# A change to a kernel

A Trainium2 kernel in raw Bass. Each change is traced through the code before it is run; then its result is given, and at the end why.

## The inputs

The reference program's inputs, by name, type and shape:

~~~text
L0_attn_x: float32 [8, 512, 128]
L0_attn_W_DKV: float32 [128, 32]
L0_attn_W_UK: float32 [32, 128]
L0_attn_W_UV: float32 [32, 128]
L0_attn_W_UQ: float32 [128, 128]
L0_attn_W_O: float32 [128, 128]
L0_ffn_w_gate: float32 [352, 128]
L0_ffn_w_up: float32 [352, 128]
L0_ffn_w_down: float32 [128, 352]
L1_attn_qkv_w: float32 [384, 128]
L1_attn_qkv_b: float32 [384]
L1_attn_out_w: float32 [128, 128]
L1_attn_out_b: float32 [128]
L1_attn_decay_alpha: float32 [16]
L1_ffn_Wg: float32 [128, 32]
L1_ffn_W1: float32 [32, 128, 128]
L1_ffn_b1: float32 [32, 128]
L1_ffn_W2: float32 [32, 128, 128]
L1_ffn_b2: float32 [32, 128]
~~~

## The kernel

This version passes the check below. Parts that the changes do not touch are left out, as marked.

~~~python
from contextlib import ExitStack
import numpy as np
import concourse.bass as bass
from concourse import mybir
F32 = mybir.dt.float32
BF16 = mybir.dt.bfloat16
I32 = mybir.dt.int32
ALU = mybir.AluOpType
ACT = mybir.ActivationFunctionType
AX = mybir.AxisListType.X
P = 128
D = 128
SEQS = 8
T = 512
NT = T // P
TILES = SEQS * NT
HEADS = 16
# ... lines 18 to 22 left out
EXPERTS = 32
SLOT_TILES = 96
HALF = HEADS // 2
GROUP = 4
STEP_GROUPS = 3
# ... lines 28 to 37 stand in the diff
K_PARTS = (0, 1, 2, 0, 1, 0)
PRODUCT_ROWS = len(Q_PARTS) * HD
# ... lines 40 to 60 left out
def value_groups(layer):
    units = score_units(layer)[1]
# ... lines 63 to 78 left out
def script(k):
# ... lines 80 to 84 left out
    side = []
# ... lines 86 to 100 left out
    if routed_sequence(k) is not None:
        side += [("R", 0), ("R", 1), ("R", 2), ("R", 3), ("RN", 0), ("R", 4)]
        if routed_sequence(k) == SEQS - 1:
# ... lines 104 to 111 stand in the diff
    n_slots = max(len(units_a), 1)
    next_a = 0
# ... lines 114 to 139 left out
class Counts:
# ... lines 141 to 144 left out
    def at(self, k):
        return self.c[k]
MISC = ("PJ", "PN", "V", "MT", "OT", "ONT", "WO", "EX", "EH", "EY", "XT", "LG", "RN", "TE", "CT", "CB")
class Net:
    def __init__(self, nc, ins, out):
        self.nc, self.ins, self.out = nc, ins, out
        self.ctx = ExitStack()
    def sb(self, name, shape, dt=F32, ctx=None):
        return (ctx or self.ctx).enter_context(self.nc.sbuf_tensor(name, shape, dt))
    def pb(self, name, shape, dt=F32, ctx=None):
        return (ctx or self.ctx).enter_context(self.nc.psum_tensor(name, shape, dt))
    def sem(self, name, ctx=None):
        return (ctx or self.ctx).enter_context(self.nc.semaphore(name))
    def dram(self, name, shape, dt=F32):
        return self.nc.dram_tensor(name, shape, dt, kind="Internal").ap()
def load_constants(n, f):
    nc, I = n.nc, n.ins
    n.x = n.sb("x", [P, TILES, D])
    n.ident = n.sb("ident", [P, P])
# ... lines 164 to 168 left out
    n.zeros = n.sb("zeros", [P, T])
    n.ones_b = n.sb("ones_b", [P, P], BF16)
    n.upper = n.sb("upper", [P, P], BF16)
    n.xnT_dram = n.dram("xnT_dram", (SEQS, D, T))
# ... lines 173 to 181 stand in the diff
    n.memset_sem = n.sem("ones_set")
    n.Q = n.sb("Q", [ROWS, 4, HALF, T], BF16)
# ... lines 184 to 188 left out
    A = HEADS + 1
# ... lines 190 to 195 left out
    w_zeroed, w_loaded = n.sem("w_zeroed", f), n.sem("w_loaded", f)
    with ExitStack() as k, nc.Block() as block:
# ... lines 198 to 213 left out
        def _(sp):
            sp.dma_start(raw[:, 0:1], I["alpha_rows"]).then_inc(loaded, 16)
            sp.dma_start(raw[:, 1:A], I["alpha_all"]).then_inc(loaded, 16)
            sp.dma_start(pat[:], I["c_qpat"]).then_inc(loaded, 16)
            sp.dma_start(n.ident[:], I["c_ident"]).then_inc(n.x_sem, 16)
            for s in range(4):
                sp.dma_start(n.x[:, 8 * s:8 * s + 8, :], x_v[:, 8 * s:8 * s + 8, :]).then_inc(n.x_sem, 16)
# ... lines 221 to 225 left out
            for s, name in enumerate(("L0_ffn_w_gate", "L0_ffn_w_up")):
                for q in range(FFC):
                    m = P if q < 2 else rem
# ... lines 229 to 238 stand in the diff
                             (n.dist, "c_dist"), (n.upper, "c_upper")):
                pool.dma_start(dst[:], I[src]).then_inc(n.const_sem, 16)
        @block.vector
        def _(dve):
# ... lines 243 to 250 left out
            def then(ins):
                nonlocal step
                ins.then_inc(v, 1)
                step += 1
                dve.wait_ge(v, step)
# ... lines 256 to 277 left out
def quant_scales(dve, v, am, sc, rs, sem, base):
    dve.tensor_reduce(am, v, AX, ALU.max, apply_absolute_value=True).then_inc(sem, 1)
    dve.wait_ge(sem, base + 1)
    dve.tensor_scalar(sc, am, 1.0 / 6.0, 1e-12, ALU.mult, ALU.max).then_inc(sem, 1)
    dve.wait_ge(sem, base + 2)
    dve.reciprocal(rs, sc).then_inc(sem, 1)
def quant_grid(dve, v, rs, x, unit, sem, base):
    dve.wait_ge(sem, base + 3)
    dve.tensor_tensor(blocks(x), blocks(v), bc(rs, BLK), ALU.mult).then_inc(sem, 1)
    dve.wait_ge(sem, base + 4)
    dve.tensor_scalar(unit.bitcast(I32), x.bitcast(I32), EXPONENT, None, ALU.bitwise_and).then_inc(sem, 1)
    dve.wait_ge(sem, base + 5)
    dve.tensor_scalar(unit, unit, 1.0, ROUND_HALVES, ALU.max, ALU.mult).then_inc(sem, 1)
    dve.wait_ge(sem, base + 6)
    dve.tensor_tensor(x, x, unit, ALU.add).then_inc(sem, 1)
# ... lines 293 to 391 left out
def ffn(n):
    nc = n.nc
    HW = NT * FF
    with ExitStack() as c:
# ... lines 396 to 418 left out
        slots_zeroed = n.sem("slots_zeroed", c)
        rem = FF - 2 * P
        with nc.Block() as block:
# ... lines 422 to 430 stand in the diff
                        sp.wait_ge(S["xn_kept"], b + 1)
                        sp.dma_start(n.xnT_dram[bass.ds(b, 1)].rearrange("o d t -> d (o t)"),
                                     xnT[:, p, :]).then_inc(stored[p], 16)
# ... lines 434 to 440 stand in the diff
                    base = QUANT_STEPS * b
# ... lines 442 to 445 left out
                def scale(w, b, p, turned):
# ... lines 447 to 449 left out
                    dve.tensor_tensor(blocks(buf[w + "t"][:, p]), blocks(buf[w + "n"][:]),
                                      bc(buf[w + "sc"][:], BLK), ALU.mult).then_inc(S[w + "_q"], 1)
                def sx(b, p):
                    if not (isinstance(b, int) and b < 2):
                        dve.wait_ge(S["xn_turned"], b - 1)
                    for i in range(NT):
                        tile = b * NT + i
                        dve.tensor_scalar(buf["xv"][:, p, i * D:(i + 1) * D],
                                          n.x[:, bass.ds(tile, 1), :].rearrange("p o k -> p (o k)"),
                                          n.mean[:, bass.ds(tile, 1)], n.rstd[:, bass.ds(tile, 1)],
                                          ALU.subtract, ALU.mult).then_inc(S["normed"], 1)
# ... lines 461 to 468 left out
                def multiply(b, p, tiles):
                    for i in tiles:
                        dve.wait_ge(S["silu"], NT * b + i + 1)
                        dve.tensor_tensor(buf["hv"][:, p, i * FF:(i + 1) * FF], ps_u[:, i % 2, 0:FF],
                                          silu[:, i % 2, :], ALU.mult).then_inc(S["h_ready"], 1)
# ... lines 474 to 477 left out
                def s10(b, p):
                    dve.wait_ge(S["down"], b + 1)
                    xv = n.x[:, bass.ds(b * NT, NT), :]
                    dve.tensor_tensor(xv, ps_d[:], xv, ALU.add).then_inc(S["added"], 1)
                run_ffn_steps(dve, [(0, sh), (1, sm), (0, sh_rest), (1, sm_rest), (2, sx), (-1, s10)])
                dve.wait_ge(S["added"], SEQS)
# ... lines 484 to 565 left out
def load_attention_weights(n, sp, layer):
# ... lines 567 to 581 left out
    for dst, src in loads:
        sp.dma_start(dst, src).then_inc(n.aw_loaded[layer], 16)
# ... lines 584 to 597 left out
def attention(n):
    nc, I = n.nc, n.ins
    with ExitStack() as c:
        L = "a_"
# ... lines 602 to 618 left out
        psM = n.pb(L + "psM", [P, T], ctx=c)
        scr = n.dram(L + "stack", (2, 2, HEADS, PRODUCT_ROWS, T), BF16)
        a_ready = n.sem(L + "scores_for_max_ready", c)
        a_free = n.sem(L + "maxima_taken", c)
# ... lines 623 to 626 left out
        misc_free = n.sem(L + "misc_read", c)
# ... lines 628 to 636 left out
        xn1 = n.sb("xn1", [P, NT, D], ctx=c)
        xnT1 = n.sb("xnT1", [P, T], ctx=c)
        stats = n.sb("ln_stats", [P, NT, 6], ctx=c)
# ... lines 640 to 646 stand in the diff
            return Counts([sum(x[0] in kinds for x in scripts[k]) for k in range(STEPS)])
        nA, nB, nM, nO = counts("A"), counts("B"), counts(*MISC), counts("OC")
# ... lines 649 to 654 left out
        def misc_index(k, pos):
            return nM.at(k) + sum(x[0] in MISC for x in scripts[k][:pos])
        def find_misc(k, what):
            return misc_index(k, scripts[k].index(what))
# ... lines 659 to 661 left out
            return 32 * loads(half) + (16 if layer_of(half) == 1 else 0)
# ... lines 663 to 689 stand in the diff
                                         "slots_ready", "tile_experts_ready"))
# ... lines 691 to 704 stand in the diff
                def load_xnT(b):
                    src = n.xnT_dram if b < SEQS else n.xnT1_dram
                    sp.dma_start(xnT[:, b % 2, :], src[b % SEQS:b % SEQS + 1].rearrange("o d t -> d (o t)")
# ... lines 708 to 732 left out
                def load_weights(e, first_tile):
                    for t in range(GROUP):
                        x = sp.value_load(n.tile_expert[0:1, first_tile + t:first_tile + t + 1], min_val=0, max_val=EXPERTS - 1)
                        sp.dma_start(ew[:, e, t, :], I["expert_w"][bass.ds(x, 1)].rearrange("o d h -> d (o h)")
# ... lines 737 to 742 stand in the diff
                    if k == 0:
                        load_xnT(1)
                    for pos, (what, arg) in enumerate(scripts[k]):
# ... lines 746 to 754 left out
                        elif what == "MT":
                            sp.wait_ge(misc_free, misc_index(k, pos) + 1)
# ... lines 757 to 760 left out
                            if k % 2 == 0 and k // 2 + 1 < 2 * SEQS:
                                if k // 2 + 1 >= SEQS:
                                    sp.wait_ge(xnT1_stored, 16 * (k // 2 + 2 - SEQS))
# ... lines 764 to 774 stand in the diff
                            sp.dma_start(n.xnT1_dram[b:b + 1].rearrange("o d t -> d (o t)"), xnT1[:]).then_inc(xnT1_stored, 16)
                    if k + 2 < HALVES:
                        if k >= 2:
                            sp.wait_ge(b_ready, nB.at(k + 1))
# ... lines 779 to 781 left out
                        if LAYER_HALVES <= k + 2 < LAYER_HALVES + 4:
                            load_bias_rows(k + 2)
# ... lines 784 to 797 stand in the diff
                    step(k)
                sp.wait_ge(misc_free, nM.at(STEPS))
                store_x(SEQS - 1, SEQS)
                sp.wait_ge(out_stored, 16 * SEQS)
            @block.tensor
            def _(pe):
# ... lines 804 to 809 left out
                def step(k):
                    t = k % 2
                    for pos, (what, arg) in enumerate(scripts[k]):
                        if what in MISC:
                            idx = misc_index(k, pos)
                            if idx:
                                pe.wait_ge(misc_free, idx)
# ... lines 817 to 843 left out
                        elif what == "MT":
                            pe.wait_ge(max_split, 4 * nMT.at(k) + 4)
# ... lines 846 to 859 left out
                        elif what == "RN":
# ... lines 861 to 866 left out
                            for i in range(NT):
                                m = pe.matmul(psM[:, NT * E:(NT + 1) * E], n.ones_b[:], flat[:, i * E:(i + 1) * E],
                                              start=(i == 0), stop=(i == NT - 1))
# ... lines 870 to 876 stand in the diff
                                pe.wait_ge(combined, SEQS)
                            for i in range(NT):
                                m = pe.transpose(psM[0:E, i * P:(i + 1) * P], combine[:, arg * NT + i, :], n.ident[:])
                            m.then_inc(misc_ready, 1)
                        elif what == "CB":
                            for i in range(NT):
                                m = pe.matmul(psM[:, i * D:(i + 1) * D], ct[:, i * P:(i + 1) * P], n.b2[:], start=True, stop=True)
                            m.then_inc(misc_ready, 1)
# ... lines 885 to 891 stand in the diff
                            for i in range(GROUP):
                                m = pe.matmul(psM[:, i * P:(i + 1) * P], ew[:, arg, i, 0:D], xT[:, arg, i * P:(i + 1) * P],
# ... lines 894 to 900 left out
                        elif what == "A":
# ... lines 902 to 908 left out
                            if u >= 2:
                                pe.wait_ge(a_free, u - 1)
# ... lines 911 to 935 left out
                        elif what == "PV":
                            layer = layer_of(k - 2)
                            members = value_groups(layer)[arg]
                            if arg == 0 and nO.at(k):
                                pe.wait_ge(o_copied, nO.at(k))
                            pe.wait_ge(p_ready, nB.at(k) + members[-1] + 1)
# ... lines 942 to 972 left out
            def _(act):
                def project(k, pos, b, arg):
                    layer = b // SEQS
                    act.wait_ge(misc_ready, misc_index(k, pos) + 1)
                    if arg == "C":
                        act.activation(ckv[:, b % 2, :], psM[0:LATENT, :], ACT.Copy).then_inc(misc_free, 1)
# ... lines 979 to 989 left out
                    act.activation(parts[:, s, 0, :], psM[:], f, bias=bias, scale=scale).then_inc(misc_free, 1)
                def step(k):
# ... lines 992 to 995 left out
                    for pos, (what, arg) in enumerate(scripts[k]):
                        if what in ("PJ", "PN"):
                            project(k, pos, 0 if what == "PJ" else k // 2 + 1, arg)
                        elif what == "MT":
                            act.wait_ge(misc_ready, misc_index(k, pos) + 1)
                            if k > 2:
                                act.wait_ge(max_loaded[(k - 3) % 4], 48 * loads(k - 3))
                            act.activation(mparts[:, (k - 1) % 2, :], psM[0:3 * HALF, :], ACT.Copy).then_inc(misc_free, 1)
# ... lines 1004 to 1012 left out
                        elif what == "OC":
                            act.wait_ge(pv_done, nPV.at(k + 1))
# ... lines 1015 to 1018 left out
                        elif what == "XT":
                            act.wait_ge(misc_ready, misc_index(k, pos) + 1)
                            if finished(k):
                                act.wait_ge(xnT1_stored, 16 * finished(k))
                            act.activation(xnT1[:], psM[:], ACT.Copy).then_inc(misc_free, 1)
# ... lines 1024 to 1026 left out
                        elif what == "R" and arg == 3:
                            act.wait_ge(gap_ready, routed_sequence(k) + 1)
# ... lines 1029 to 1036 stand in the diff
                            act.wait_ge(misc_ready, misc_index(k, pos) + 1)
                            for i in range(GROUP):
                                m = act.activation(hT[:, arg, i * P:(i + 1) * P], psM[:, i * P:(i + 1) * P], ACT.Gelu,
                                                   bias=ew[:, arg, i, 2 * D:2 * D + 1])
                            m.then_inc(misc_free, 1)
                        elif what == "ONT":
                            act.wait_ge(misc_ready, misc_index(k, pos) + 1)
                            act.activation(ONT[:], psM[:], ACT.Copy).then_inc(misc_free, 1)
# ... lines 1045 to 1047 left out
            def _(dve):
                chained = 0
                def then(ins):
                    nonlocal chained
                    ins.then_inc(chain, 1)
                    chained += 1
                    dve.wait_ge(chain, chained)
# ... lines 1055 to 1061 left out
                def route(b, stage):
# ... lines 1063 to 1066 left out
                    if stage == 0:
                        then(dve.tensor_reduce(mx, logits[:], AX, ALU.max))
                        dve.tensor_tensor(pr[:], logits[:], bc(mx, E), ALU.subtract).then_inc(shifted, 1)
# ... lines 1070 to 1077 left out
                    elif stage == 3:
                        find_top(top2, id2, hot_b[1])
                        dve.tensor_tensor(count[:], hot_b[0], hot_b[1], ALU.add).then_inc(count_ready, 1)
                        dve.tensor_tensor(dif, top2, top1, ALU.subtract).then_inc(gap_ready, 1)
                    elif stage == 4:
# ... lines 1083 to 1088 left out
                        dve.tensor_tensor(combine[:, tiles, :], eq[:], pr[:], ALU.add).then_inc(combined, 1)
                def place(stage):
                    if stage == 0:
# ... lines 1092 to 1094 left out
                        then(dve.tensor_copy(ends[0][:], nt[:]))
                        for at, d in enumerate((1, 2, 4, 8, 16)):
# ... lines 1097 to 1103 stand in the diff
                        then(dve.tensor_scalar(first[:], first[:], float(P), None, ALU.mult))
                        then(dve.tensor_tensor(before[:], before[:], first[:].unsqueeze(1).broadcast_to([P, TILES, E]), ALU.add))
                    else:
                        j = stage - 1
# ... lines 1108 to 1120 stand in the diff
                    dve.tensor_tensor(f, f, msplit[:, :, 0, :], ALU.subtract).then_inc(max_split, 1)
                    dve.wait_ge(max_split, base + 2)
# ... lines 1123 to 1125 left out
                def step(k):
                    for pos, (what, arg) in enumerate(scripts[k]):
                        if what == "A":
# ... lines 1129 to 1132 left out
                            dve.wait_ge(a_ready, u + 1)
                            src = psA[:, u % 2, :, 0:w] if T // w == 1 else \
# ... lines 1135 to 1144 stand in the diff
                                dve.wait_ge(misc_ready, find_misc(k - 1, ("MT", 0)) + 1)
                            split_max(maxes[:, (k - 1) % 2], 4 * nMT.at(k))
                        elif what == "LS":
                            b = finished(k)
                            base = 12 * b
                            dve.wait_ge(misc_free, find_misc(k, ("WO", 0)) + 1)
# ... lines 1151 to 1153 left out
                            dve.tensor_tensor(mean[:], stats[:, :, 1], stats[:, :, 4], ALU.add).then_inc(ln_step, 1)
                            dve.tensor_tensor(dm[:], stats[:, :, 1], stats[:, :, 4], ALU.subtract).then_inc(ln_step, 1)
                            dve.tensor_tensor(m2[:], stats[:, :, 2], stats[:, :, 5], ALU.add).then_inc(ln_step, 1)
                            dve.wait_ge(ln_step, base + 7)
                            dve.tensor_scalar(mean[:], mean[:], 0.5, None, ALU.mult).then_inc(ln_step, 1)
                            dve.tensor_tensor(dm[:], dm[:], dm[:], ALU.mult).then_inc(ln_step, 1)
                            dve.wait_ge(ln_step, base + 9)
                            dve.scalar_tensor_tensor(m2[:], dm[:], float(P // 4), m2[:], ALU.mult, ALU.add).then_inc(ln_step, 1)
                            dve.wait_ge(ln_step, base + 10)
                            dve.tensor_scalar(m2[:], m2[:], 1.0 / D, EPS, ALU.mult, ALU.add).then_inc(ln_step, 1)
                        elif what == "LN":
# ... lines 1165 to 1168 left out
                            if b:
                                dve.wait_ge(xn_copied, b)
# ... lines 1171 to 1174 left out
                        elif what == "LG":
                            dve.wait_ge(misc_ready, misc_index(k, pos) + 1)
                            dve.tensor_copy(logits[:], psM[:, 0:NT * E].rearrange("p (i e) -> p i e", e=E)).then_inc(misc_free, 1)
                        elif what == "R":
                            if arg == 0:
                                dve.wait_ge(misc_free, find_misc(k - 1, ("LG", 0)) + 1)
                            route(routed_sequence(k), arg)
                        elif what == "RN":
                            b = routed_sequence(k)
                            dve.wait_ge(misc_ready, misc_index(k, pos) + 1)
# ... lines 1185 to 1187 left out
                            dve.tensor_tensor(run[:], psM[:, NT * E:(NT + 1) * E], run[:], ALU.add).then_inc(misc_free, 1)
                            dve.wait_ge(misc_free, misc_index(k, pos) + 1)
                        elif what == "F":
# ... lines 1191 to 1197 stand in the diff
                            dve.tensor_tensor(xv, psM[:].rearrange("p (i d) -> p i d", d=D), xv, ALU.add).then_inc(misc_free, 1)
                        elif what == "EX":
                            dve.wait_ge(misc_ready, misc_index(k, pos) + 1)
# ... lines 1201 to 1207 stand in the diff
                                dve.wait_ge(pv_done, nPV.at(k))
                            src = psM[:].rearrange("p (i r j d) -> p i r j d", i=NT, r=4, j=4)
                            for r in range(4):
                                m = dve.tensor_copy(V[:, (k // 2) % 2, :, r, :, HD * r:HD * (r + 1)], src[:, :, r])
                            m.then_inc(misc_free, 1)
                        elif what == "OT":
                            dve.wait_ge(misc_ready, misc_index(k, pos) + 1)
                            o = psM[:].rearrange("p (m w) -> p m w", w=32)
                            den, val = 16 * (1 - arg), 16 * arg
                            dve.reciprocal(rden[:, arg], o[:, :, den:den + 2]).then_inc(den_ready, 1)
                            dve.wait_ge(den_ready, ot_index(k, pos) + 1)
# ... lines 1219 to 1223 left out
                            ).then_inc(misc_free, 1)
                        elif what == "WO":
                            dve.wait_ge(misc_ready, misc_index(k, pos) + 1)
                            if k == STEPS - 1:
                                dve.wait_ge(added, 2 * TILES)
# ... lines 1229 to 1238 stand in the diff
                for k in range(STEPS):
                    step(k)
# ... lines 1241 to 1261 stand in the diff
                    pool.tensor_tensor(parts3[1], f, n.zeros[0:f.shape[0], :], ALU.add).then_inc(split_step, 1)
                    pool.wait_ge(split_step, base + 2)
                    pool.tensor_tensor(parts3[2], f, parts3[1], ALU.subtract).then_inc(done, 1)
                def step(k):
                    splits = nQK.at(k)
                    for pos, (what, arg) in enumerate(scripts[k]):
                        if what in ("PJ", "PN") and arg != "C":
                            pool.wait_ge(misc_free, misc_index(k, pos) + 1)
                            s = "QK".index(arg)
                            split(qkf[:, s, :], [parts[:, s, x, :] for x in range(3)], 2 * splits, parts_ready)
                            splits += 1
# ... lines 1273 to 1300 stand in the diff
    n = Net(nc, ins, out)
    with n.ctx:
        n.mean = n.sb("mean", [P, TILES])
        n.rstd = n.sb("rstd", [P, TILES])
        with ExitStack() as f:
            load_constants(n, f)
# ... lines 1307 to 1317 stand in the diff
          'L0_ffn_w_gate', 'L0_ffn_w_up', 'L0_ffn_w_down', 'L1_attn_qkv_w', 'L1_attn_qkv_b',
          'L1_attn_out_w', 'L1_attn_out_b', 'L1_attn_decay_alpha', 'L1_ffn_Wg', 'L1_ffn_W1', 'L1_ffn_b1',
          'L1_ffn_W2', 'L1_ffn_b2']
def const_arrays():
# ... lines 1322 to 1331 left out
    for kt in range(NT):
        sign = np.sign(t // P - kt)
# ... lines 1334 to 1339 stand in the diff
        "c_mask_k": np.where(up.T, NEG, 0).astype(np.float32),
        "c_dist": -np.abs(i[:, None] - i[None, :]).astype(np.float32),
        "c_upper": up.astype(np.float32),
# ... lines 1343 to 1349 stand in the diff
    from concourse.bass_utils import run_bass_kernel_spmd
    a = {k: np.ascontiguousarray(inputs[k]) for k in INPUTS}
# ... lines 1352 to 1360 left out
    ins = {k: nc.dram_tensor("in_" + k, v.shape, mybir.dt.from_np(v.dtype), kind="ExternalInput").ap()
# ... lines 1362 to 1366 left out
~~~

## The check

Each version is built for the chip and then run in the instruction-level simulator with its race detector on. The run must end, and the outputs must be finite and agree with the reference within bounds. A version can fail by a data race, a semaphore race, a deadlock, NaN or inf, wrong values, a read of memory that it has not written, or a refusal by the build. The simulator fills memory that was never written with NaN and refuses most reads of bytes that still belong to an earlier tile.

## Change 1, to the kernel above

~~~diff
--- before.py
+++ after.py
@@ -28,10 +28,11 @@
 LAYER_HALVES = 2 * SEQS
 HALVES = 2 * LAYER_HALVES
 STEPS = HALVES + 2
-EXPERT_STEPS = range(LAYER_HALVES + 6, LAYER_HALVES + 14)
-AFTER = EXPERT_STEPS[-1] + 1
+SCATTER_STEPS = range(LAYER_HALVES + 4, LAYER_HALVES + 8)
+EXPERT_STEPS = range(LAYER_HALVES + 8, LAYER_HALVES + 16)
 assert SLOT_TILES == STEP_GROUPS * GROUP * len(EXPERT_STEPS)
-LOAD_TILES = SLOT_TILES + STEP_GROUPS * GROUP
+ROW = D + 1
+NO_TOKEN = 2 * TILES * P
 EPS = 1e-5
 SCALE = float(1.0 / np.sqrt(np.float32(HD)))
 Q_PARTS = (0, 0, 0, 1, 1, 2)
@@ -104,8 +105,9 @@
             side += [("F", 0), ("TE", 0), ("F", 1), ("F", 2)]
     if k in EXPERT_STEPS:
         side += [(what, e) for what in ("EX", "EH", "EY") for e in range(STEP_GROUPS)]
-    if k in (AFTER, AFTER + 1):
-        side += [(what, b) for b in range(4 * (k - AFTER), 4 * (k - AFTER) + 4) for what in ("CT", "CB")]
+    if k in SCATTER_STEPS[1:3]:
+        first = 4 * (k - SCATTER_STEPS[1])
+        side += [(what, b) for b in range(first, first + 4) for what in ("CT", "CB")]
     done_b = 0
     groups = value_groups(layer_of(k - 2)) if units_b else []
     due = 0
@@ -173,9 +175,10 @@
     n.wg = n.sb("wg", [P, EXPERTS])
     n.b2 = n.sb("b2", [EXPERTS, D])
     n.expert = n.sb("expert", [P, EXPERTS])
-    n.slot_tile = n.sb("slot_tile", [LOAD_TILES, 1])
-    n.xs_dram = n.dram("xs", (LOAD_TILES * P, D))
-    n.ys_dram = n.dram("ys", (SLOT_TILES * P, D))
+    n.slot_tile = n.sb("slot_tile", [SLOT_TILES, 1])
+    n.xs_dram = n.dram("xs", (SLOT_TILES * P, ROW))
+    n.y_dram = n.dram("y", (NO_TOKEN + SLOT_TILES * P, D))
+    n.row_id = n.sb("row_id", [P, 2, TILES], I32)
     n.xnT1_dram = n.dram("xnT1_dram", (SEQS, D, T))
     n.const_sem = n.sem("constants_loaded")
     n.x_sem = n.sem("x_loaded")
@@ -229,10 +232,11 @@
                     sp.dma_start(w[0:m, (s * FFC + q) * D:(s * FFC + q + 1) * D],
                                  I[name][q * P:q * P + m, :]).then_inc(w_loaded, 16)
             sp.dma_start(w[:, 2 * FFC * D:], I["L0_ffn_w_down"]).then_inc(w_loaded, 16)
-            for dst, name in ((n.wg, "L1_ffn_Wg"), (n.b2, "L1_ffn_b2"), (n.expert, "c_expert"), (n.slot_tile, "c_slot_tile")):
+            for dst, name in ((n.wg, "L1_ffn_Wg"), (n.b2, "L1_ffn_b2"), (n.expert, "c_expert"), (n.slot_tile, "c_slot_tile"),
+                              (n.row_id, "c_row_id")):
                 sp.dma_start(dst[:], I[name]).then_inc(n.x_sem, 16)
             sp.wait_ge(w_loaded, 16 * 7)
-            sp.wait_ge(n.x_sem, 16 * 9)
+            sp.wait_ge(n.x_sem, 16 * 10)
         @block.gpsimd
         def _(pool):
             for dst, src in ((n.identb, "c_ident"), (n.mask_q, "c_mask_q"), (n.mask_k, "c_mask_k"),
@@ -422,9 +426,8 @@
             @block.sync
             def _(sp):
                 weights = load_attention_weights(n, sp, 0)
-                for s in range(LOAD_TILES // NT):
-                    sp.dma_start(n.xs_dram[s * NT * P:(s + 1) * NT * P].rearrange("(t p) d -> p t d", p=P),
-                                 n.zeros[:].rearrange("p (t d) -> p t d", d=D)).then_inc(slots_zeroed, 16)
+                for s in range(SLOT_TILES // NT):
+                    sp.dma_start(n.xs_dram[s * T:(s + 1) * T], n.ins["c_no_token"][s * T:(s + 1) * T]).then_inc(slots_zeroed, 16)
                 with sp.Fori(0, SEQS // 2) as g:
                     for p in range(2):
                         b = 2 * g + p
@@ -434,7 +437,7 @@
                 for p in range(2):
                     sp.wait_ge(stored[p], 16 * SEQS // 2)
                 sp.wait_ge(n.aw_loaded[0], weights)
-                sp.wait_ge(slots_zeroed, 16 * (LOAD_TILES // NT))
+                sp.wait_ge(slots_zeroed, 16 * (SLOT_TILES // NT))
             @block.vector
             def _(dve):
                 def quantise(w, b, p):
@@ -640,7 +643,8 @@
         mean, dm, m2, sd, rstd = (n.sb("ln_" + x, [P, NT], ctx=c) for x in ("mean", "dm", "m2", "sd", "rstd"))
         ln_step, sd_ready, xn_ready, xnT1_stored, eyes, bias_scaled, xn_copied = (
             n.sem(x, c) for x in ("ln_step", "sd_ready", "xn_ready", "xnT1_stored", "alpha_eyes", "bias_scaled", "xn_copied"))
-        xn_all = n.slots_flat[:, 0:TILES * D].rearrange("p (t d) -> p t d", d=D)
+        xn_all = n.slots_flat[:, 0:TILES * ROW].rearrange("p (t d) -> p t d", d=ROW)
+        ids = n.slots_flat[:, 0:TILES * ROW].bitcast(I32).rearrange("p (t d) -> p t d", d=ROW)[:, :, D]
         units = [score_units(x) for x in range(2)]
         scripts = [script(k) for k in range(STEPS)]
         def counts(*kinds):
@@ -663,27 +667,30 @@
         def finished(k):
             return (k - 4) // 2 if k % 2 == 0 else 2 * SEQS - 1
         G3 = STEP_GROUPS
-        xs = n.slots_flat[:, 0:G3 * GROUP * D].rearrange("p (e t d) -> p e t d", e=G3, t=GROUP)
+        xs = n.slots_flat[:, 0:G3 * GROUP * ROW].rearrange("p (e t d) -> p e t d", e=G3, t=GROUP)
+        xs_id = n.slots_flat[:, 0:G3 * GROUP * ROW].bitcast(I32).rearrange("p (e t d) -> p e t d", e=G3, t=GROUP)
         wsz = 2 * D + 1
-        w0 = G3 * GROUP * D
+        w0 = G3 * GROUP * ROW
         ew = n.slots_flat[:, w0:w0 + G3 * GROUP * wsz].rearrange("p (e t h) -> p e t h", e=G3, t=GROUP)
         x0 = w0 + G3 * GROUP * wsz
+        assert x0 + G3 * GROUP * P <= n.slots_flat.shape[1]
         xT = n.slots_flat[:, x0:x0 + G3 * GROUP * P].rearrange("p (e t) -> p e t", e=G3)
         hT, ys = xT, xs
-        got = n.slots_flat[:, 0:16 * 2 * D].rearrange("p (s j d) -> p s j d", j=2, d=D)
+        got = n.slots_flat[:, 0:4 * 2 * NT * D].rearrange("p (q j i d) -> p q j i d", q=4, j=2, i=NT)
         E = EXPERTS
         logits, pr, eq = (n.sb("r_" + x, [P, NT, E], ctx=c) for x in ("logits", "pr", "eq"))
         count = n.sb("r_count", [P, NT, E], BF16, ctx=c)
         small = n.sb("r_small", [P, 9, NT], ctx=c)
-        combine, before, work = (n.sb("r_" + x, [P, TILES, E], ctx=c) for x in ("combine", "before", "work"))
+        combine, before = (n.sb("r_" + x, [P, TILES, E], ctx=c) for x in ("combine", "before"))
         slot_sum = n.sb("r_slot_sum", [P, 2, TILES], ctx=c)
-        tail = TILES * D
+        tail = TILES * ROW
         hot = [n.slots_flat[:, tail + j * TILES * E // 2:tail + (j + 1) * TILES * E // 2].bitcast(BF16)
                .rearrange("p (t e) -> p t e", e=E) for j in range(2)]
+        work = n.slots_flat[:, tail + TILES * E:tail + 2 * TILES * E].rearrange("p (t e) -> p t e", e=E)
         run, nt, first = (n.sb("r_" + x, [P, E], ctx=c) for x in ("run", "nt", "first"))
         ends = [n.sb(f"r_ends{j}", [P, E], ctx=c) for j in range(2)]
-        cmp = n.sb("r_cmp", [LOAD_TILES, E], ctx=c)
-        te = n.sb("r_te", [LOAD_TILES, 1], ctx=c)
+        cmp = n.sb("r_cmp", [SLOT_TILES, E], ctx=c)
+        te = n.sb("r_te", [SLOT_TILES, 1], ctx=c)
         ct = n.slots_flat[0:E, tail:tail + T]
         chain, shifted, acted, gap_ready, count_ready, combined, slots_ready, te_ready = (
             n.sem("r_" + x, c) for x in ("chain", "shifted", "acted", "gap_ready", "count_ready", "combined",
@@ -691,14 +698,14 @@
         placed = n.sem("slots_filled", c)
         xs_loaded = [n.sem(f"slots_loaded{e}", c) for e in range(G3)]
         w_loaded = [n.sem(f"expert_loaded{e}", c) for e in range(G3)]
-        ys_stored = [n.sem(f"results_stored{e}", c) for e in range(G3)]
-        gathered = [n.sem(f"gathered{q}", c) for q in range(4)]
+        results_sent = [n.sem(f"results_sent{e}", c) for e in range(G3)]
+        ids_set = n.sem("row_ids_set", c)
+        results_loaded = [n.sem(f"results_loaded{q}", c) for q in range(4)]
         added = n.sem("choices_added", c)
         out_stored = n.sem("out_stored", c)
         out_v = n.out.rearrange("b (i p) d -> p (b i) d", p=P)
         def expert_round(k):
             return k - EXPERT_STEPS[0] + 1
-        ROUTED = 5 + 2 * (SEQS - 1)
         with nc.Block() as block:
             @block.sync
             def _(sp):
@@ -737,6 +744,11 @@
                                      ).then_inc(w_loaded[e], 16)
                 def slot_rows(dram, group):
                     return dram.rearrange("(g t p) d -> g p t d", t=GROUP, p=P)[group]
+                def load_results(b):
+                    for j in range(2):
+                        row = (j * TILES + b * NT) * P
+                        sp.dma_start(got[:, b % 4, j], n.y_dram[row:row + T].rearrange("(i p) d -> p i d", p=P)
+                                     ).then_inc(results_loaded[b % 4], 16)
                 def store_x(b0, b1):
                     sp.dma_start(out_v[:, b0 * NT:b1 * NT, :], n.x[:, b0 * NT:b1 * NT, :]).then_inc(out_stored, 16)
                 def step(k):
@@ -764,11 +776,11 @@
                                 load_xnT(k // 2 + 1)
                         elif what == "EY":
                             group = STEP_GROUPS * (k - EXPERT_STEPS[0]) + arg
-                            sp.wait_ge(misc_free, misc_index(k, pos) + 1)
-                            sp.dma_start(slot_rows(n.ys_dram, group), ys[:, arg]).then_inc(ys_stored[arg], 16)
-                            load_weights(arg, (group + STEP_GROUPS) * GROUP)
-                            sp.wait_ge(ys_stored[arg], 16 * expert_round(k))
-                            sp.dma_start(xs[:, arg], slot_rows(n.xs_dram, group + STEP_GROUPS)).then_inc(xs_loaded[arg], 16)
+                            if k != EXPERT_STEPS[-1]:
+                                sp.wait_ge(misc_free, misc_index(k, pos) + 1)
+                                load_weights(arg, (group + STEP_GROUPS) * GROUP)
+                                sp.wait_ge(results_sent[arg], 16 * GROUP * expert_round(k))
+                                sp.dma_start(xs[:, arg], slot_rows(n.xs_dram, group + STEP_GROUPS)).then_inc(xs_loaded[arg], 16)
                         elif what == "XT":
                             sp.wait_ge(misc_free, misc_index(k, pos) + 1)
                             b = finished(k)
@@ -784,14 +796,20 @@
                     if k == 3:
                         load_attention_weights(n, sp, 1)
                     if k == EXPERT_STEPS[0] - 1:
-                        sp.wait_ge(misc_free, find_misc(ROUTED, ("TE", 0)) + 1)
+                        sp.wait_ge(misc_free, find_misc(SCATTER_STEPS[2], ("CB", SEQS - 1)) + 1)
                         sp.wait_ge(placed, 16 * 2 * TILES)
                         for e in range(STEP_GROUPS):
                             sp.dma_start(xs[:, e], slot_rows(n.xs_dram, e)).then_inc(xs_loaded[e], 16)
                             load_weights(e, e * GROUP)
                     if k == HALVES:
-                        sp.wait_ge(added, 2 * TILES)
-                        for b in range(0, SEQS - 1):
+                        for e in range(STEP_GROUPS):
+                            sp.wait_ge(results_sent[e], 16 * GROUP * len(EXPERT_STEPS))
+                        for b in range(4):
+                            load_results(b)
+                        for b in range(SEQS - 1):
+                            sp.wait_ge(added, 2 * NT * (b + 1))
+                            if b < 4:
+                                load_results(b + 4)
                             store_x(b, b + 1)
                 load_xnT(0)
                 for k in range(STEPS):
@@ -870,7 +888,7 @@
                             m.then_inc(misc_ready, 1)
                         elif what == "TE":
                             pe.wait_ge(te_ready, 1)
-                            pe.matmul(psM[0:1, 0:LOAD_TILES], te[:], n.ident[0:LOAD_TILES, 0:LOAD_TILES],
+                            pe.matmul(psM[0:1, 0:SLOT_TILES], te[:], n.ident[0:SLOT_TILES, 0:SLOT_TILES],
                                       start=True, stop=True).then_inc(misc_ready, 1)
                         elif what == "CT":
                             if arg == 0:
@@ -885,7 +903,7 @@
                         elif what == "EX":
                             pe.wait_ge(xs_loaded[arg], 16 * expert_round(k))
                             for i in range(GROUP):
-                                m = pe.transpose(psM[:, i * P:(i + 1) * P], xs[:, arg, i, :], n.ident[:])
+                                m = pe.transpose(psM[:, i * P:(i + 1) * P], xs[:, arg, i, 0:D], n.ident[:])
                             m.then_inc(misc_ready, 1)
                         elif what == "EH":
                             pe.wait_ge(w_loaded[arg], 16 * GROUP * expert_round(k))
@@ -1029,8 +1047,7 @@
                             act.activation(small[:, 6, :], small[:, 6, :], ACT.Exp).then_inc(acted, 1)
                         elif what == "CT":
                             if arg == 0:
-                                for e in range(STEP_GROUPS):
-                                    act.wait_ge(w_loaded[e], 16 * GROUP * (len(EXPERT_STEPS) + 1))
+                                act.wait_ge(slots_ready, 2)
                             act.wait_ge(misc_ready, misc_index(k, pos) + 1)
                             act.activation(ct, psM[0:E, :], ACT.Copy).then_inc(misc_free, 1)
                         elif what == "EH":
@@ -1097,7 +1114,7 @@
                             src, dst = ends[at % 2], ends[1 - at % 2]
                             dve.tensor_copy(dst[:, 0:d], src[:, 0:d])
                             then(dve.tensor_tensor(dst[:, d:], src[:, d:], src[:, :E - d], ALU.add))
-                        then(dve.tensor_scalar(cmp[:], ends[1][0:LOAD_TILES, :], n.slot_tile[:], None, ALU.is_le))
+                        then(dve.tensor_scalar(cmp[:], ends[1][0:SLOT_TILES, :], n.slot_tile[:], None, ALU.is_le))
                         then(dve.tensor_reduce(te[:], cmp[:], AX, ALU.add))
                         dve.tensor_scalar(te[:], te[:], float(E - 1), None, ALU.min).then_inc(te_ready, 1)
                         then(dve.tensor_tensor(first[:], ends[1][:], nt[:], ALU.subtract))
@@ -1108,13 +1125,15 @@
                         then(dve.tensor_tensor(work[:], before[:], hot[j], ALU.mult))
                         then(dve.tensor_reduce(slot_sum[:, j, :], work[:], AX, ALU.add))
                         dve.tensor_copy(n.slots[:, j, :], slot_sum[:, j, :]).then_inc(slots_ready, 1)
-                def add_choices(t):
-                    dve.wait_ge(gathered[t // 4 % 4], 128 * (t // 16 + 1))
+                def add_choices(b):
+                    dve.wait_ge(results_loaded[b % 4], 32 * (b // 4 + 1))
                     for j in range(2):
-                        if j:
-                            dve.wait_ge(added, 2 * t + 1)
-                        dve.scalar_tensor_tensor(n.x[:, t, :], got[:, t % 16, j, :], n.weights[:, j, t:t + 1],
-                                                 n.x[:, t, :], ALU.mult, ALU.add).then_inc(added, 1)
+                        for i in range(NT):
+                            t = b * NT + i
+                            if j:
+                                dve.wait_ge(added, 2 * NT * b + i + 1)
+                            dve.scalar_tensor_tensor(n.x[:, t, :], got[:, b % 4, j, i, :], n.weights[:, j, t:t + 1],
+                                                     n.x[:, t, :], ALU.mult, ALU.add).then_inc(added, 1)
                 def split_max(f, base):
                     dve.tensor_copy(msplit[:, :, 0, :], f).then_inc(max_split, 1)
                     dve.wait_ge(max_split, base + 1)
@@ -1135,10 +1154,6 @@
                                 psA[:, u % 2].rearrange("p b (x w) -> p (b x) w", w=w)
                             dve.tensor_reduce(maxes[:, k % 2, i, heads[0]:heads[0] + len(heads)], src, AX,
                                               ALU.max, negate=True).then_inc(a_free, 1)
-                            if k == AFTER + 1:
-                                if arg == 0:
-                                    dve.wait_ge(misc_free, nM.at(k))
-                                add_choices(arg)
                         elif what == "MT":
                             dve.wait_ge(a_free, nA.at(k))
                             if k > 1:
@@ -1191,7 +1206,7 @@
                             place(arg)
                         elif what == "TE":
                             dve.wait_ge(misc_ready, misc_index(k, pos) + 1)
-                            dve.tensor_copy(n.tile_expert[:], psM[0:1, 0:LOAD_TILES]).then_inc(misc_free, 1)
+                            dve.tensor_copy(n.tile_expert[:], psM[0:1, 0:SLOT_TILES]).then_inc(misc_free, 1)
                         elif what == "CB":
                             dve.wait_ge(misc_ready, misc_index(k, pos) + 1)
                             xv = n.x[:, arg * NT:(arg + 1) * NT, :]
@@ -1201,7 +1216,7 @@
                             dve.tensor_copy(xT[:, arg], psM[:]).then_inc(misc_free, 1)
                         elif what == "EY":
                             dve.wait_ge(misc_ready, misc_index(k, pos) + 1)
-                            dve.tensor_copy(ys[:, arg].rearrange("p t d -> p (t d)"), psM[:]).then_inc(misc_free, 1)
+                            dve.tensor_copy(ys[:, arg, :, 0:D], psM[:].rearrange("p (t d) -> p t d", d=D)).then_inc(misc_free, 1)
                         elif what == "V":
                             dve.wait_ge(misc_ready, misc_index(k, pos) + 1)
                             if k > 2:
@@ -1229,10 +1244,10 @@
                             b = finished(k) % SEQS
                             xv = n.x[:, b * NT:(b + 1) * NT, :]
                             dve.tensor_tensor(xv, psM[:].rearrange("p (i d) -> p i d", i=NT), xv, ALU.add).then_inc(misc_free, 1)
-                    if k == HALVES:
+                    if k >= HALVES:
                         dve.wait_ge(misc_free, nM.at(k + 1))
-                        for t in range(16, TILES):
-                            add_choices(t)
+                        for b in range(4 * (k - HALVES), 4 * (k - HALVES) + 4):
+                            add_choices(b)
                 dve.memset(run[:], 0.0).then_inc(chain, 1)
                 chained += 1
                 dve.wait_ge(chain, chained)
@@ -1241,21 +1256,19 @@
                 dve.wait_ge(misc_free, nM.at(STEPS))
             @block.gpsimd
             def _(pool):
-                placements = [(j, t) for j in range(2) for t in range(TILES)]
-                def scatter(from_, to):
-                    for j, t in placements[from_:to]:
+                def scatter(index):
+                    j, t = index // TILES, index % TILES
+                    pool.indirect_dma_start(
+                        out=n.xs_dram, out_offset=bass.IndirectOffsetOnAxis(ap=n.slots[:, j, t:t + 1], axis=0),
+                        in_=n.slots_flat[:, t * ROW:(t + 1) * ROW], in_offset=None).then_inc(placed, 16)
+                def set_ids(j):
+                    pool.tensor_copy(ids, n.row_id[:, j, :]).then_inc(ids_set, 1)
+                    pool.wait_ge(ids_set, j + 1)
+                def send_results(e):
+                    for i in range(GROUP):
                         pool.indirect_dma_start(
-                            out=n.xs_dram, out_offset=bass.IndirectOffsetOnAxis(ap=n.slots[:, j, t:t + 1], axis=0),
-                            in_=n.slots_flat[:, t * D:(t + 1) * D], in_offset=None).then_inc(placed, 16)
-                def gather(t0):
-                    for t in range(t0, t0 + 16):
-                        if t >= 16 and t % 4 == 0:
-                            pool.wait_ge(added, 2 * (t - 12))
-                        for j in range(2):
-                            pool.indirect_dma_start(
-                                out=got[:, t % 16, j, :], out_offset=None, in_=n.ys_dram,
-                                in_offset=bass.IndirectOffsetOnAxis(ap=n.slots[:, j, t:t + 1], axis=0)
-                            ).then_inc(gathered[t // 4 % 4], 16)
+                            out=n.y_dram, out_offset=bass.IndirectOffsetOnAxis(ap=xs_id[:, e, i, D:ROW], axis=0),
+                            in_=ys[:, e, i, 0:D], in_offset=None).then_inc(results_sent[e], 16)
                 def split(f, parts3, base, done):
                     pool.tensor_tensor(f, f, parts3[0], ALU.subtract).then_inc(split_step, 1)
                     pool.wait_ge(split_step, base + 1)
@@ -1273,28 +1286,25 @@
                         elif what == "LN":
                             b = finished(k)
                             pool.wait_ge(xn_ready, b + 1)
-                            pool.tensor_tensor(xn_all[:, b * NT:(b + 1) * NT, :], xn1[:],
+                            pool.tensor_tensor(xn_all[:, b * NT:(b + 1) * NT, 0:D], xn1[:],
                                                n.zeros[:].rearrange("p (i d) -> p i d", d=D), ALU.add).then_inc(xn_copied, 1)
+                        elif what == "A" and k in SCATTER_STEPS:
+                            index = len(units[1][0]) * (k - SCATTER_STEPS[0]) + arg
+                            if index % TILES == 0:
+                                pool.wait_ge(xn_copied, SEQS)
+                                if index:
+                                    pool.wait_ge(placed, 16 * TILES)
+                                set_ids(index // TILES)
+                                pool.wait_ge(slots_ready, index // TILES + 1)
+                            pool.wait_ge(a_free, nA.at(k) + arg)
+                            scatter(index)
+                        elif what == "EY":
+                            pool.wait_ge(misc_free, misc_index(k, pos) + 1)
+                            send_results(arg)
                     if 1 <= k <= 3:
                         pool.tensor_tensor(
                             n.alpha_eye[:, :, k - 1, :], n.ident[:].unsqueeze(1).broadcast_to([P, HEADS, P]),
                             n.alpha_parts[:, k - 1, 1:].unsqueeze(2).broadcast_to([P, HEADS, P]), ALU.mult).then_inc(eyes, 1)
-                    if k == ROUTED:
-                        pool.wait_ge(xn_copied, SEQS)
-                        pool.wait_ge(slots_ready, 1)
-                        scatter(0, 28)
-                    elif k == ROUTED + 1:
-                        scatter(28, 32)
-                        pool.wait_ge(slots_ready, 2)
-                        scatter(32, 64)
-                    elif k in (AFTER, AFTER + 1):
-                        if k == AFTER:
-                            pool.wait_ge(slots_ready, 2)
-                            for e in range(STEP_GROUPS):
-                                pool.wait_ge(ys_stored[e], 16 * len(EXPERT_STEPS))
-                                pool.wait_ge(xs_loaded[e], 16 * (len(EXPERT_STEPS) + 1))
-                                pool.wait_ge(w_loaded[e], 16 * GROUP * (len(EXPERT_STEPS) + 1))
-                        gather(16 * (k - AFTER))
                 for k in range(STEPS):
                     step(k)
 def program(nc, ins, out):
@@ -1307,11 +1317,11 @@
             layernorm_stats(n, 0)
             ffn(n)
         allocate_attention_weights(n, None, 1)
-        n.slots_flat = n.sb("slots_flat", [P, STEP_GROUPS * GROUP * (2 * D + 2 * D + 1)])
+        n.slots_flat = n.sb("slots_flat", [P, TILES * ROW + 2 * TILES * EXPERTS])
         n.alpha_eye = n.sb("alpha_eye", [P, HEADS, 3, P], BF16)
         n.slots = n.sb("slots", [P, 2, TILES], I32)
         n.weights = n.sb("weights", [P, 2, TILES])
-        n.tile_expert = n.sb("tile_expert", [1, LOAD_TILES], I32)
+        n.tile_expert = n.sb("tile_expert", [1, SLOT_TILES], I32)
         prepare_values(n)
         attention(n)
 INPUTS = ['L0_attn_x', 'L0_attn_W_DKV', 'L0_attn_W_UK', 'L0_attn_W_UV', 'L0_attn_W_UQ', 'L0_attn_W_O',
@@ -1334,6 +1344,8 @@
         pat[:, kt, 0] = sign
         pat[:, kt, 1] = -sign * (t - P * kt)
     up = (i[:, None] < i[None, :])
+    no_token = np.zeros((SLOT_TILES * P, ROW), np.int32)
+    no_token[:, D] = NO_TOKEN + np.arange(SLOT_TILES * P)
     return {
         "c_ident": np.eye(P, dtype=np.float32),
         "c_mask_q": np.where(up, NEG, 0).astype(np.float32),
@@ -1343,7 +1355,9 @@
         "c_krows": rows,
         "c_qpat": pat.reshape(P, T),
         "c_expert": np.broadcast_to(np.arange(EXPERTS, dtype=np.float32) - 2 * EXPERTS, (P, EXPERTS)).copy(),
-        "c_slot_tile": np.arange(LOAD_TILES, dtype=np.float32).reshape(LOAD_TILES, 1),
+        "c_row_id": (i[:, None, None] + P * np.arange(TILES) + TILES * P * np.arange(2)[:, None]).astype(np.int32),
+        "c_no_token": no_token.view(np.float32),
+        "c_slot_tile": np.arange(SLOT_TILES, dtype=np.float32).reshape(SLOT_TILES, 1),
     }
 def kernel(**inputs):
     import concourse.bacc as bacc
~~~

### Trace

1. Hunks in order.
- Constants: SCATTER_STEPS 20..23, EXPERT_STEPS 24..31 (was 22..29), ROW 129, NO_TOKEN 8192. LOAD_TILES and AFTER go.
- Script: CT/CB move to steps 21 and 22.
- DRAM: xs rows of 129, new `y_dram`, new `row_id` in SBUF, x_sem wait 160.
- ffn: `xs_dram` filled from `c_no_token`.
- Attention views of `slots_flat`: xn_all, ids, xs, xs_id, ew, xT, got, hot, work, ct.
- Semaphores: results_sent, ids_set, results_loaded replace ys_stored and gathered.
- SP: `load_results`, EY reload, the start of expert loads, the step 32 block.
- PE: TE width 96, EX slice. ACT: CT waits `slots_ready`.
- DVE: place, `add_choices` by sequence, EY copy, additions at `k >= HALVES`.
- Pool: scatter at A units, `set_ids`, `send_results`.
- Allocations and host constants.

2. Constants. 3*4*8 = 96 equals SLOT_TILES, so the assertion holds. Step 21 gives b 0..3 and step 22 gives b 4..7. `find_misc(SCATTER_STEPS[2], ("CB", SEQS - 1))` looks for ("CB", 7) in script 22, where it exists. This closes.

3. Start-up. x_sem receives ident (1), x (4) and five constants: 10 DMAs, 160, matching `16 * 10`. `c_row_id` has shape [128, 2, 32], that of `row_id`. `slots_zeroed` gets 24 DMAs and the wait is 16*24. The rows 8192..20479 named by `c_no_token` fit in `y_dram` (20480 rows).

4. Layout of `slots_flat`, in fp32 columns of 6176: xn_all 0..4128; hot[0] 4128..4640; hot[1] 4640..5152; work 5152..6176; ct 4128..4640; xs 0..1548; ew 1548..4632; xT 4632..6168. The assertion 6168 <= 6176 holds. got takes 4*2*4*128 = 4096.
Does ct overwrite hot[0] early? ACT has `act.wait_ge(slots_ready, 2)`, and the DVE chain finished its hot[0] multiply before the second increment. Does ew overwrite ct or xn_all early? SP waits for the last CB and for `placed` 1024. Closed. Growth is 80 bytes plus 256 for row_id, with 4096 bytes of work removed from separate space.

5. Row ids. `ids` is column D of each 129-wide row, int32 on both sides. The values stay below 2^24, so a Pool copy is exact even through fp32. `pool.wait_ge(ids_set, j + 1)` precedes the scatters. The id is p + 128t + 4096j, and `load_results` reads rows from (j*32 + 4b)*128, the same numbering.
Before the ids of j = 1 are written, are the scatters of j = 0 finished reading? `pool.wait_ge(placed, 16 * TILES)` at index 32 needs all 32 of them, 512. Closed.

6. Scatter count. Are there 16 A units per step in layer 1? `score_units` is left out, but the old code called `add_choices(arg)` on A units of step 31 for tiles 0..15 and then did 16..31, so 16 fits. 4*16 = 64 scatters, matching `placed` 1024. The wait `a_free >= nA.at(k) + arg` names only units that stand earlier in the script, so it introduces no forward wait of its own.

7. Bias products moved to steps 21 and 22. CB updates n.x on DVE, beside WO of step 20 on sequence 0. The skill page "VectorE: DVE Perf Modes" warns that the engine's drain does not protect a same-engine read after write. Here PE issues a MISC item only after `misc_free` reaches its index, and DVE waits `misc_ready`, so the WO write has completed. Closed.

8. Expert rounds. Step 24 has round 1: PE waits xs_loaded 16 and w_loaded 64. DVE writes ys over xs columns 0..127 after the transposes; column 128 keeps the id. Pool waits for `misc_free` of EY, then sends four scatters. In the middle, step 27, round 4: SP waits results_sent 256, which is 64*4, before reloading xs. In step 31 nothing is reloaded, and the final wait is 64*8 = 512. Can a round-two increment meet a round-one wait? The next send needs xs reloaded after that wait. Closed. Every real (j, t, p) id is sent once, so the loaded rows are written.

9. Final additions: who increments `added`, and who waits? Each `add_choices(b)` makes 2*4 = 8 increments. The changed end of the DVE step is:
`if k >= HALVES:` ... `for b in range(4 * (k - HALVES), 4 * (k - HALVES) + 4): add_choices(b)`.
With HALVES = 32 and STEPS = 34, the end of step 32 handles b 0..3 and leaves `added` at 32. The end of step 33 handles b 4..7 and would bring it to 64.
Within one call: for b = 3, i = 0, j = 1 the wait is 2*4*3 + 0 + 1 = 25. The 24 earlier ones plus the j = 0 increment reach it. That is correct.

10. Does anything wait for all 64 before the end of step 33? The unchanged WO branch says:
`if k == STEPS - 1:` `dve.wait_ge(added, 2 * TILES)`, that is, 64 at k = 33. Does step 33 contain WO? `finished(k)` gives (k-4)//2 for even k, so step 32 finishes 14, and the odd branch returns 2*SEQS - 1 = 15, used only for a last odd step. Sequence 15 is the layer-1 work of b = 7, and its output product must be added by WO in step 33. The script lines that emit it are left out, but the printed guard inside WO and the odd branch of `finished` have no use otherwise.

11. Order on DVE at step 33: the loop over `scripts[k]` runs first and reaches WO, with `added` = 32. The wait asks for 64. The missing 32 increments are later instructions in the same DVE stream. No other engine increments `added`: `scalar_tensor_tensor(...).then_inc(added, 1)` on DVE is the only source. In the old code, tiles 0..15 were added in step 31 and tiles 16..31 at the end of step 32, so 64 was there before step 33. The wait was not changed with the moved additions.

12. The other parties. SP in step 32 waits `added` 8*(b+1): 8, 16, 24, 32 are met, loading results 4..7. At b = 4 it waits for 40 and stays there, since DVE is stuck. The loads for b 4..7 complete but do not release DVE, which waits on `added` and not on `results_loaded`. SP's wait for 40 also stands ahead of all its step 33 work, which could itself hold back DVE before WO. Either way the increments past 32 are never issued. PE stops later on `misc_free`. No clear or alternative increment exists.

13. Weighing. Steps 2 to 8 show no data or value fault on the printed lines. Steps 9 to 12 show a wait placed before the increments it needs on its own in-order engine, certain on every schedule and independent of data. It comes before any output comparison. The forecast is a hang in step 33, the last step, with DVE waiting for `added` >= 64 at 32. The only reservation is the unseen script line that places WO in step 33.

Verdict before the run: it deadlocks (chance of passing: 3 in 100).

### Result

The version deadlocked.

~~~text
DeadlockException: Deadlock detected!
simulate(): machine quiescent with 6 timeline(s) still parked — deadlock:
  Core 0: DVE waits for an instruction of its own.
  The program has branches, so an instruction said to be still to come may never run.
  Core 0: DVE is stuck at I-18690 (TensorTensor, kernel.py:1246): choices_added (Sem193) is 32 and must be >= 64. DVE I-18693 (TensorScalarPtr, kernel.py:1135) would add 1, but comes 2 instructions after this wait, on the same engine; 31 more instructions would add to it.
  Core 0: SP is stuck at I-3534 (DMACopy, kernel.py:753): choices_added (Sem193) is 32 and must be >= 40. DVE I-18693 (TensorScalarPtr, kernel.py:1135) would add 1, but comes 2 instructions after I-18690, where DVE is stuck; 31 more instructions would add to it.
  Core 0: ACT is stuck at I-19541 (EventSemaphore, just after kernel.py:1061): barrier_Pool_Activation_PE_DVE_SP_release (Sem97) is 0 and must be >= 1. PL I-19550 (EventSemaphore) would add 4, but comes 1 instruction after I-19549, where PL is stuck.
  Core 0: PE is stuck at I-19543 (EventSemaphore, just after kernel.py:986): barrier_Pool_Activation_PE_DVE_SP_release (Sem97) is 0 and must be >= 1. PL I-19550 (EventSemaphore) would add 4, but comes 1 instruction after I-19549, where PL is stuck.
  Core 0: PL is stuck at I-19549 (EventSemaphore, just after kernel.py:1269): barrier_Pool_Activation_PE_DVE_SP_gather (Sem96) is 2 and must be >= 4. SP I-19546 (Drain, just after kernel.py:753) would add 1, but comes 5 instructions after I-3534, where SP is stuck; 1 more instruction would add to it.
~~~

## Trying a fix

Step 11 found it: I-18690, the WO addition, needs `choices_added` 64, has 32, and blocks its own later increments. SP's wait for 40 follows. WO needs no such wait, but the final `store_x(SEQS - 1, SEQS)` relied on it through `misc_free`, so SP must await 64 itself.

~~~diff
--- before.py
+++ after.py
@@ -816,4 +816,5 @@
                     step(k)
                 sp.wait_ge(misc_free, nM.at(STEPS))
+                sp.wait_ge(added, 2 * TILES)
                 store_x(SEQS - 1, SEQS)
                 sp.wait_ge(out_stored, 16 * SEQS)
@@ -1240,6 +1241,4 @@
                         elif what == "WO":
                             dve.wait_ge(misc_ready, misc_index(k, pos) + 1)
-                            if k == STEPS - 1:
-                                dve.wait_ge(added, 2 * TILES)
                             b = finished(k) % SEQS
                             xv = n.x[:, b * NT:(b + 1) * NT, :]
~~~

WO of sequence 7 touches no tile added in step 32, and the later additions still wait for `misc_free` at `nM.at(k + 1)`. DVE then carries `added` to 64, which releases SP's stores, the last included. PE and ACT already stood at the final barrier, so nothing else should block. The remaining risk is a wrong value or a race in the new result rows, hidden until now. A pass is likely. Chance of passing: 88 in 100.

The patched version passed the check.

The pass confirms that the last step completes with the WO wait removed and that outputs agree within bounds; the patched version was not run on a chip. The patch cures the fault and gives up no part of the change. The added wait before `store_x(SEQS - 1, SEQS)` was never tested alone, so its need rests on the code: the last additions now come after WO. Issuing them ahead of WO was another place to mend.

## Why change 1 failed

The rule, that a wait cannot be met by later instructions of its own in-order engine, comes from the message; the Trainium skill's page "TensorE: Matmul & The Clock Gate" gives VectorE's queue as strict FIFO. Before the change the guard in WO was safe, because tiles 0..15 were added in step 31 and 16..31 at the end of step 32. A chip would hang too (not run).

The trace in hindsight. The forecast was right. Steps 9 to 11 decided it.

Step 12 is false where it says "PE stops later on `misc_free`". The message has PE at the closing barrier's release, past all its own work. Its worry that SP's stop "could itself hold back DVE before WO" did not come about: DVE reached the WO TensorTensor.

Step 10 rested on left-out script lines for WO in step 33; the stuck TensorTensor and the value 64 settle it. Step 6's 16 units per step was inferred from the old code. The failing run ended before the output comparison; the patched version passed it, which agrees with steps 4 to 8 finding no value fault but does not prove each argument in them.

To carry over. When accumulating work with a counted semaphore moves to a later step, list every wait on that semaphore, including unchanged guards on the same engine, and check that its increments still come earlier in that engine's stream. Before dropping such a guard, check what later waits relied on it.
